# A change to a kernel

A Trainium2 kernel in raw Bass. Each change is traced through the code before it is run; then its result is given, and at the end why.

## The inputs

The reference program's inputs, by name, type and shape:

~~~text
x: float32 [16, 256, 1024]
ctx_2048: float32 [16, 256, 1024]
L0_attn_w_q: float32 [1024, 1024]
L0_attn_w_k: float32 [1024, 1024]
L0_attn_w_v: float32 [1024, 1024]
L0_attn_w_o: float32 [1024, 1024]
L0_ffn_A: float32 [8, 64, 1024]
L0_ffn_B: float32 [8, 1024, 64]
L0_ffn_Wr: float32 [8, 1024]
L0_ffn_br: float32 [8]
~~~

## The kernel

This version passes the check below. Parts that the changes do not touch are left out, as marked.

~~~python
from contextlib import ExitStack
import numpy as np
import concourse.bass as bass
from concourse import mybir
F32 = mybir.dt.float32
F16 = mybir.dt.float16
U32 = mybir.dt.uint32
MANTISSA, ONE_BITS = 0x007FFFFF, 0x3F800000
BF16 = mybir.dt.bfloat16
ALU = mybir.AluOpType
ACT = mybir.ActivationFunctionType
AX = mybir.AxisListType
P = 128
NB = 16
T = 256
NT = T // P
D = 1024
DT = D // P
H = 16
HD = D // H
NPAIR = H // 2
GROUP = 128
NG = D // GROUP
BANK = 512
NJ = 3
PVW = HD + 2
E = 8
# ... lines 28 to 48 left out
def split_product(pe, out, lhs, rhs, n_tiles, part=None, exact=None):
    for a in part or range(n_tiles):
        terms = [t for t in ((0, 1), (1, 0), (0, 0)) if a > 0 or exact is None or t[exact] == 0]
        for t in terms:
            last = pe.matmul(out, lhs(t[0], a), rhs(t[1], a), start=a == 0 and t is terms[0],
                             stop=a == n_tiles - 1 and t == (0, 0))
    return last
def half_tile(i, a):
    return a if i == 0 else DT + a - 1
def causal_scores(pe, banks, q, k, done):
    rows = [slice(HD * e, HD * e + HD) for e in range(2)]
# ... lines 60 to 63 left out
    for i, j in ((0, 1), (1, 0), (0, 0)):
        for e in range(2):
            last = pe.matmul(banks[e][:, P:3 * P], q(i, rows[e], 1), k(j, rows[e]),
                             start=(i, j) == (0, 1), stop=(i, j) == (0, 0))
            if (i, j) == (0, 0):
                last.then_inc(done, 1)
def masked_scores(dve, scores, least, bank, mask, scale, done):
    for n, cols, hidden in ((0, slice(0, P), mask[:, P:2 * P]), (1, slice(P, 3 * P), mask[:])):
        dve.tensor_tensor_reduce(scores[:, cols], bank[:, cols], hidden, scale, NO_SCORE,
                                 ALU.add, ALU.min, least[:, n:n + 1]).then_inc(done, 1)
def exponentials(act, prob, least, sums=None):
    for n, cols in enumerate((slice(0, P), slice(P, 3 * P))):
        last = act.activation(prob[:, cols], prob[:, cols], ACT.Exp, scale=-1.0,
                              bias=least[:, n:n + 1],
                              accum_out=None if sums is None else sums[:, n:n + 1])
    return last
def weights_times_values(pe, out, pT, v, h, width=HD + 1):
    for q, blocks in ((0, ((0, 0),)), (1, ((1, 0), (2, 1)))):
        for b, kt in blocks:
            for i, j in ((1, 0), (0, 1), (0, 0)):
                last = pe.matmul(out[:, q, 0:width], pT(i, b), v[:, j, kt, h, :],
# ... lines 85 to 90 stand in the diff
    with ExitStack() as st:
        def sb(name, shape, dt=F32):
            return st.enter_context(nc.sbuf_tensor(name, shape, dt))
        ident = sb("ident", [P, P])
        mask = sb("mask", [P, 2 * P])
        ps_j = [st.enter_context(nc.psum_tensor(f"ps_j{k}", [P, BANK], F32)) for k in range(NJ)]
        ps_s = [st.enter_context(nc.psum_tensor(f"ps_s{k}", [P, BANK], F32)) for k in range(2)]
        ps_t = [st.enter_context(nc.psum_tensor(f"ps_t{k}", [P, BANK], F32)) for k in range(2)]
        ps_o = st.enter_context(nc.psum_tensor("ps_o", [P, BANK], F32))
        banks = (ps_j, ps_s, ps_t, ps_o)
        consts = (ident, mask)
        with ExitStack() as tmp:
            begun = second_half_inputs(nc, tmp, "ahead",
                                       (("a_in", [P, ERT, D]), ("b_in", [P, DT, ER]),
                                        ("r_in", [E, D])))
        yT_last = st.enter_context(nc.semaphore("yT_last"))
        left = self_attention(nc, consts, banks, (w_q, w_k, w_v, w_o), rope_cos, rope_sin, x,
                              scratch, queries, A, B, Wr, br, ctx, begun, yT_last)
        second_half(nc, consts, banks, scratch, queries, ctx, begun, left, yT_last, out)
def second_half_inputs(nc, st, name, between):
    def sb(what, shape, dt=F32):
        return st.enter_context(nc.sbuf_tensor(f"{what}_{name}", shape, dt))
    kept = [sb("aT", [P, 2, DT, ER], F16), sb("bT", [P, 2, ERT, D], F16), sb("kv", [P, NT, D]),
            sb("rT", [P, 2, DT, E], F16), sb("bias", [P, E]), sb("rank_of", [P, E]),
            sb("kT", [P, 2, 2, DT, T], F16), sb("qT0", [P, NT, 2 * D], F16)]
    inner = [sb(*b) for b in between]
    return kept + [sb("v2", [P, 2, NT, 2, D], F16)] + inner
def self_attention(nc, consts, banks, mats, rope_cos, rope_sin, x, scratch, queries,
                   A, B, Wr, br, ctx, begun, yT_last):
    st = ExitStack()
    def sb(name, shape, dt=F32):
        return st.enter_context(nc.sbuf_tensor(name, shape, dt))
# ... lines 123 to 129 stand in the diff
    xT = sb("xT", [P, 2, 2, DT, T], F16)
# ... lines 131 to 137 stand in the diff
    raw = sb("raw", [P, 2, 2, T])
    qk = sb("qk", [P, 2, 2, T], F16)
    prob = sb("prob", [P, 2, 3 * P])
    halves = sb("halves", [P, 2, 2, 3 * P], F16)
    probT = sb("probT", [P, 2, 2, 3, P], F16)
    negmax = sb("negmax", [P, 2, NT])
    rinv = sb("rinv", [P, 2, NT])
    stats = sb("stats", [P, 2, 6])
    small = sb("small", [P, 8])
    minus_half, nothing = small[:, 0:1], small[:, 1:2]
    rstd, mv = small[:, 2:3], small[:, 3:5]
    parts = small[:, 5:8]
    NS = 4
    asum = sb("asum", [P, NS, NG])
# ... lines 152 to 156 left out
    high = sb("high", [P, NS, NG], F16)
    low = sb("low", [P, NS, NG])
    def staging(name, slots, pairs):
        with ExitStack() as tmp:
            return [tmp.enter_context(nc.sbuf_tensor(f"{n}_{name}", shape, dt)) for n, shape, dt in
                    (("stage", [P, slots, D], F32), ("below", [P, D], F16),
                     ("sign", [P, pairs, D], F16), ("rows", [P, pairs, NWH * P], F16))]
    first_set = staging("qkv", NS, 2)
    woT = sb("wT3", [P, NWH, D], F16)
    with ExitStack() as tmp:
        last_set = [tmp.enter_context(nc.sbuf_tensor(n, shape, dt)) for n, shape, dt in
                    (("stage_o0", [P, D], F32), ("below_o", [P, D], F16), ("sign_o", [P, D], F16),
                     ("rows_o", [P, NWH * P], F16), ("stage_o1", [P, D], F32))]
    q2T = sb("q2T", [P, 2 * DT, P], F16)
    xres = sb("xres", [P, 2, BANK])
    factor_o = sb("factor_o", [P, D])
    yT = sb("yT", [P, 2, DT, T], F16)
# ... lines 174 to 179 left out
    GP = NB * NPAIR
    SCORES, SUMS = 1, 2
# ... lines 182 to 194 left out
    GEND = GP + 4
# ... lines 196 to 216 left out
    experts = {GP: list(range(3)), GP + 1: list(range(3, 10)), GP + 2: list(range(10, NX + 4))}
# ... lines 218 to 222 left out
    for g in range(GEND):
        order += [("qk", g, 0)] if g < GP else []
# ... lines 225 to 243 left out
    q_load[GP], q_load[GP + 2] = NM - 2, NM - 1
# ... lines 245 to 259 left out
    with st:
        def sem(name):
            return st.enter_context(nc.semaphore(name))
# ... lines 263 to 297 left out
        j_free = [sem(f"j_free{k}") for k in range(NBANK)]
        raw_done = sem("raw_done")
        cos_done = sem("cos_done")
        sin_done = sem("sin_done")
        rot_done = sem("rot_done")
        qk_hi = sem("qk_hi")
        qk_done = sem("qk_done")
        s_ready = sem("s_ready")
        max_done = sem("max_done")
        exp_done = sem("exp_done")
        prob_hi = sem("prob_hi")
        prob_lo = sem("prob_lo")
        probT_in = sem("probT_in")
        x_hi = sem("x_hi")
        x_lo = sem("x_lo")
# ... lines 313 to 318 stand in the diff
        yT_in = sem("yT_in")
        ln_stat = sem("ln_stat")
        ln_pow = sem("ln_pow")
        ln_done = sem("ln_done")
        zeroed = sem("zeroed")
        block = st.enter_context(nc.Block())
        def freed(c):
            if c[0] == "qk":
                return raw_done, c[1] + 1
            k = place[c] % NBANK
            return j_free[k], len([o for o in order[k:place[c] + 1:NBANK] if o[0] != "qk"])
        def x_transposed(m):
            b = m // 2
            return xT_in[b % 2], 32 * (b // 2) + 16 * (m % 2) + 16
        def transposed(c):
# ... lines 334 to 362 left out
        def _(sp):
# ... lines 364 to 372 left out
            def load_first():
                sp.wait_ge(j_ready, ready(("qk", GP - 1, 0)))
# ... lines 375 to 428 left out
            def store_sum(m):
                for j in (0, 1):
                    sp.wait_ge(*freed(("o", m // 2, 2 * (m % 2) + j)))
                sp.dma_start(scr_t[m], tile(("q", m))).then_inc(sum_stored(m)[0], 16)
            def transpose_y(b):
                sp.wait_ge(y_lo, NPAIR * b + NPAIR)
# ... lines 435 to 452 left out
            def transpose_probabilities(g):
                sp.wait_ge(prob_lo, 2 * g + 2)
                if g > 0:
                    sp.wait_ge(o_ready, g)
# ... lines 457 to 474 left out
            for g in range(GEND):
# ... lines 476 to 487 left out
                if g < GP:
                    swap(g)
                if GP - 4 <= g < GP:
                    load_experts(*((range(2), ()), (range(2, ERT), ()), ((), range(4)),
                                   ((), range(4, DT)))[g - GP + 4])
                if g == GP:
# ... lines 494 to 496 left out
                if 0 <= g - SCORES < GP:
# ... lines 498 to 506 left out
        def _(pe):
            def claim(c):
                if place[c] >= NBANK:
                    pe.wait_ge(*freed(order[place[c] - NBANK]))
# ... lines 511 to 523 left out
            def spread_factors(c):
                to = claim(c)
                last_tile = number[2 + c[1], 4 * c[2] + 3]
                pe.wait_ge(factor_done, last_tile + 1)
                for t in range(4):
                    column = factor_vo[:, c[1], 4 * c[2] + t:4 * c[2] + t + 1]
                    last = pe.matmul(to[:, bass.ts(t, P)], column.broadcast_to([P, P]), ident[:],
                                     start=True, stop=True)
                last.then_inc(j_ready, 1)
            def scores(g):
                pe.wait_ge(qk_done, g + 1)
                if g > 0:
                    pe.wait_ge(max_done, 4 * g)
                causal_scores(pe, ps_s, lambda i, r, n: qk[r, i, 0, bass.ts(n, P)],
                              lambda i, r: qk[r, i, 1], s_ready)
            def weighted_sums(g):
                b, t = g // NPAIR, g % NPAIR
                if t % 4 == 0:
# ... lines 542 to 551 stand in the diff
                b, j = c[1], c[2]
                to = claim(c)
                pe.wait_ge(*x_transposed(2 * b + j // 2))
                if b == 0 and j < 2:
                    for t in range(4):
                        pe.wait_ge(*weights_transposed(number[2, 4 * j + t]))
                split_product(pe, to[:], lambda i, a: xT[:, b % 2, i, a, bass.ts(j // 2, P)],
                              lambda i, a: wvT[:, half_tile(i, a), bass.ts(j % 2, BANK)], DT,
                              exact=1) \
                    .then_inc(j_ready, 1)
            def out_projection(c):
                b, j = c[1], c[2]
                to = claim(c)
                pe.wait_ge(yT_in, 32 * (b + 1))
                if b == 0 and j == 0:
# ... lines 567 to 572 left out
            def expert_transposes(c):
                to = claim(("w", 0, c))
                if c < 2 * ERT:
# ... lines 576 to 578 left out
                    for a in range(4):
                        last = pe.transpose(to[:, bass.ts(a, P)],
                                            a_in[:, k, bass.ts(4 * j + a, P)], ident[:])
                elif c < 2 * ERT + DT:
                    if c == 2 * ERT:
                        pe.wait_ge(b_loaded, 16 * DT)
                    for a in range(ERT):
                        last = pe.transpose(to[:, bass.ts(a, P)],
                                            b_in[:, c - 2 * ERT, bass.ts(a, P)], ident[:])
                elif c < NX:
                    pe.wait_ge(r_loaded, 16)
                    for a in range(DT):
                        last = pe.transpose(to[:, bass.ts(a, E)],
                                            r_in[:, bass.ts(a, P)], ident[0:E, 0:E])
                else:
                    if c == NX:
                        pe.wait_ge(kv_in, 16)
                    for a in range(2):
                        for n in range(NT):
# ... lines 598 to 604 stand in the diff
            for g in range(GEND):
                if g < GP:
                    queries_and_keys(g)
                for c in spread.get(g, []):
                    spread_factors(c)
                for c in experts.get(g, []):
                    expert_transposes(c)
                if 0 <= g - SCORES < GP:
                    scores(g - SCORES)
                if 0 <= g - SUMS < GP:
                    weighted_sums(g - SUMS)
                if g in extra and extra[g][0] == "v":
                    product_of_values(extra[g])
                if g in extra and extra[g][0] == "o":
                    out_projection(extra[g])
        @block.scalar
        def _(act):
            def scaled_rows(n):
# ... lines 623 to 627 left out
                for i, scale in ((0, scaleR), (1, low)):
                    if n > NQKV:
                        act.wait_ge(*half_transposed(n - 1, i))
                    for g in range(i, NG):
                        last = act.activation(rows[:, bass.ts(half_tile(i, g), P)],
                                              sign[:, bass.ts(g, GROUP)], ACT.Copy,
                                              scale=scale[:, n % NS, g:g + 1])
                    last.then_inc(halved, 1)
            def high_ahead(c):
                act.wait_ge(j_ready, ready(("w", 0, c)))
                act.activation(halves_of(c)[0], bank_of(c), ACT.Copy, scale=factor(c)) \
                    .then_inc(ahead_hi, 1)
            def high_first_values(n):
                if n == 0:
                    act.wait_ge(kv_in, 16)
                act.activation(v2[:, 0, n, 0], kv[:, n], ACT.Copy).then_inc(first_hi, 1)
            def high_tile(c):
                act.wait_ge(ln_done, norm[c] + 1)
                if split[c] > 0:
                    act.wait_ge(*transposed(splits[split[c] - 1]))
                act.activation(xh[:, 0], tile(c), ACT.Copy).then_inc(x_hi, 1)
            def high_values(c):
                b, j = c[1], c[2]
# ... lines 651 to 657 stand in the diff
                b, t = g // NPAIR, g % NPAIR
                act.wait_ge(y_done, g + 1)
                if t == 0 and b > 0:
                    act.wait_ge(yT_in, 32 * b)
                act.activation(yh[:, :, 0, bass.ts(t, P)], y[:, g % 2], ACT.Copy).then_inc(y_hi, 1)
            def projection(g):
                act.wait_ge(j_ready, ready(("qk", g, 0)))
                if g > 1:
                    act.wait_ge(qk_done, g - 1)
                t = g % NPAIR
                if g < NPAIR:
                    act.wait_ge(factor_done, number[1, t] + 1)
                for w in range(2):
                    last = act.activation(raw[:, g % 2, w], bank(("qk", g, 0))[:, bass.ts(w, T)],
                                          ACT.Copy, scale=factor_qk[:, w, t:t + 1])
                last.then_inc(raw_done, 1)
# ... lines 674 to 685 stand in the diff
                    for i in range(2):
                        act.wait_ge(*half_transposed(4 * DT - 1, i))
                to = factor_o if c[1] else factor_v
                act.activation(to[:, bass.ts(c[2], BANK)], bank(c)[:], ACT.Copy,
                               scale=1.0 / W_SCALE).then_inc(freed(c)[0], 1)
            for n in range(len(made[-1])):
                if n < NT:
                    high_tile(splits[n])
                scaled_rows(n)
                if n == NT + 3:
                    for c in spread[-1]:
                        factor_rows(c)
            for g in range(GEND):
                if 0 <= g - SUMS - 1 < GP:
                    high_y(g - SUMS - 1)
                if g < GP:
                    projection(g)
                for n in tiles_at(g, 0):
                    scaled_rows(n)
                if g - 1 in extra and extra[g - 1][0] == "v":
                    high_values(extra[g - 1])
                if 0 <= g - SCORES < GP:
# ... lines 708 to 713 stand in the diff
                    high_ahead(c)
                for n in range(NT) if g == GP + 1 else ():
                    high_first_values(n)
                if g in split_at:
                    high_tile(split_at[g])
                for n in tiles_at(g, 2):
                    scaled_rows(n)
        @block.gpsimd
        def _(pool):
            def reciprocal_root(c):
                pool.wait_ge(ln_stat, 4 * norm[c] + 4)
                pool.tensor_tensor(rstd[:], rstd[:], minus_half[:], ALU.pow).then_inc(ln_pow, 1)
            def low_first_values(n):
                pool.wait_ge(first_hi, n + 1)
                pool.tensor_tensor(v2[:, 0, n, 1], kv[:, n], v2[:, 0, n, 0], ALU.subtract)
            def halves_of_scales(n):
                u = n % NS
                pool.wait_ge(scales_done, n + 1)
                pool.tensor_tensor(high[:, u, :], bounds[:, u, 0, :],
                                   ratio[:, u:u + 1].broadcast_to([P, NG]), ALU.mult) \
                    .then_inc(high_done, 1)
                pool.wait_ge(high_done, n + 1)
                pool.tensor_tensor(low[:, u, :], scaleR[:, u, :], high[:, u, :],
                                   ALU.subtract).then_inc(low_done, 1)
            def low_tile(c):
                pool.wait_ge(x_hi, split[c] + 1)
                pool.tensor_tensor(xh[:, 1], tile(c), xh[:, 0], ALU.subtract).then_inc(x_lo, 1)
            def low_y(g):
                pair = bass.ts(g % NPAIR, P)
                pool.wait_ge(y_hi, g + 1)
                pool.tensor_tensor(yh[:, :, 1, pair], y[:, g % 2], yh[:, :, 0, pair],
                                   ALU.subtract).then_inc(y_lo, 1)
            def low_probabilities(g):
                for e in range(2):
                    pool.wait_ge(prob_hi, 2 * g + e + 1)
                    pool.tensor_tensor(halves[:, e, 1, :], prob[:, e],
                                       halves[:, e, 0, :],
                                       ALU.subtract).then_inc(prob_lo, 1)
            for k, factor in enumerate((W_SCALE, 0.5, -0.5)):
# ... lines 753 to 761 stand in the diff
                halves_of_scales(n)
                if n == 2 * NT + 1:
                    pool.wait_ge(tables_in, 32)
                    for table in (cos, sin):
                        pool.tensor_scalar(table[:], table[:], 1.0 / W_SCALE, None, ALU.mult) \
                            .then_inc(tables_done, 1)
                if n < NT:
                    low_tile(norms[n])
                if n == 2 * NT:
                    reciprocal_root(norms[NT])
            for g in range(GEND):
                for n in tiles_at(g, 0):
                    halves_of_scales(n)
                if 0 <= g - SUMS - 1 < GP:
                    low_y(g - SUMS - 1)
# ... lines 777 to 780 left out
                if 0 <= g - SCORES < GP:
# ... lines 782 to 786 left out
                for n in range(NT) if g == GP + 1 else ():
                    low_first_values(n)
        @block.vector
        def _(dve):
            def ternary(n):
                stage, below, sign, _ = staged(n)
                m, t = tiles[n]
                u = n % NS
                w = stage.rearrange("p (g i) -> p g i", g=NG)
                def compare(to, k, side):
                    dve.tensor_tensor(to.rearrange("p (g i) -> p g i", g=NG), w,
                                      bounds[:, u, k, :].unsqueeze(2)
                                      .broadcast_to([P, NG, GROUP]), side).then_inc(compared, 1)
                dve.wait_ge(*weights_loaded(n))
                dve.tensor_reduce(asum[:, u, :], w, AX.X, ALU.add,
# ... lines 802 to 808 stand in the diff
                    bounds[:, u], asum[:, u, :].unsqueeze(1).broadcast_to([P, 3, NG]),
                    SCALE_EPS * GROUP, parts.unsqueeze(2).broadcast_to([P, 3, NG]),
                    ALU.max, ALU.mult).then_inc(scaled, 1)
                dve.wait_ge(scaled, n + 1)
                factor = (factor_qk[:, m] if m < 2 else factor_vo[:, m - 2])[:, t:t + 1]
                dve.tensor_scalar(factor.bitcast(U32), bounds[:, u, 0, 0:1].bitcast(U32),
                                  MANTISSA, ONE_BITS, ALU.bitwise_and,
                                  ALU.bitwise_or).then_inc(factor_done, 1)
                dve.wait_ge(factor_done, n + 1)
                dve.reciprocal(ratio[:, u:u + 1], factor).then_inc(ratio_done, 1)
                dve.wait_ge(ratio_done, n + 1)
                dve.tensor_scalar(scaleR[:, u, :], bounds[:, u, 0, :], ratio[:, u:u + 1], None,
                                  ALU.mult).then_inc(scales_done, 1)
                compare(below, 2, ALU.is_lt)
                before = n - 2 if n < NQKV else n - 1
# ... lines 824 to 827 left out
                dve.tensor_tensor(sign, sign, below, ALU.subtract).then_inc(signs, 1)
            def tile_stats(c):
                n, divisor = norm[c], HD ** 0.5 if c[0] == "q" else 1.0
# ... lines 831 to 835 left out
                for j in range(2):
                    if c[0] == "q":
                        dve.wait_ge(*freed(("o", c[1] // 2, 2 * (c[1] % 2) + j)))
# ... lines 839 to 843 left out
                dve.tensor_scalar(rstd[:], mv[:, 1:2], LN_EPS, divisor * divisor, ALU.add,
                                  ALU.mult).then_inc(ln_stat, 1)
            def norm_apply(c):
                dve.wait_ge(ln_pow, norm[c] + 1)
                if c[0] == "q":
                    dve.wait_ge(*sum_stored(c[1]))
                dve.tensor_scalar(tile(c), tile(c), mv[:, 0:1], rstd[:],
                                  ALU.subtract, ALU.mult).then_inc(ln_done, 1)
            def scaled_values(c):
                half = c[2] % 2
                dve.wait_ge(j_ready, ready(c))
                dve.wait_ge(*freed(("f", 0, half)))
                dve.tensor_tensor(bank(c)[:], bank(c)[:], factor_v[:, bass.ts(half, BANK)],
                                  ALU.mult).then_inc(v_scaled, 1)
            def low_values(c):
                b, j = c[1], c[2]
# ... lines 860 to 868 stand in the diff
                                         ALU.mult, ALU.subtract) \
                    .then_inc(freed(("w", 0, c))[0], 1)
            def add_projection(c):
                m = 2 * c[1] + c[2] // 2
                z = tile(("q", m))[:, bass.ts(c[2] % 2, BANK)]
                dve.wait_ge(j_ready, ready(c))
                dve.wait_ge(*freed(("f", 1, c[2] % 2)))
                dve.tensor_tensor(bank(c)[:], bank(c)[:], factor_o[:, bass.ts(c[2] % 2, BANK)],
                                  ALU.mult).then_inc(out_scaled, 1)
                dve.wait_ge(*sum_loaded(m))
                dve.wait_ge(out_scaled, 4 * c[1] + c[2] + 1)
                dve.tensor_tensor(z, bank(c)[:], z, ALU.add).then_inc(freed(c)[0], 1)
            def maxima(g):
                for e in range(2):
                    dve.wait_ge(s_ready, 2 * g + e + 1)
                    if g > 0:
                        dve.wait_ge(prob_lo, 2 * g + e - 1)
                    masked_scores(dve, prob[:, e], negmax[:, e], ps_s[e], mask, -HD ** -0.5,
                                  max_done)
            def rotated(g):
                z = raw[:, g % 2]
                dve.wait_ge(swapped[g % 2], 64 * (g // 2 + 1))
                dve.tensor_tensor(z, z, cos[:].unsqueeze(1).broadcast_to([P, 2, T]), ALU.mult) \
                    .then_inc(cos_done, 1)
                dve.tensor_tensor(swp[:], swp[:], sin[:].unsqueeze(1).broadcast_to([P, 2, T]),
                                  ALU.mult).then_inc(sin_done, 1)
                dve.wait_ge(sin_done, g + 1)
                dve.wait_ge(cos_done, g + 1)
                dve.tensor_tensor(z, z, swp[:], ALU.add).then_inc(rot_done, 1)
                dve.wait_ge(rot_done, g + 1)
                if g > 0:
                    dve.wait_ge(s_ready, 2 * g)
                dve.tensor_copy(qk[:, 0], z).then_inc(qk_hi, 1)
                dve.wait_ge(qk_hi, g + 1)
# ... lines 903 to 916 stand in the diff
                if n < NT:
                    norm_apply(norms[n])
                if n < NT - 1:
                    tile_stats(norms[n + 1])
                if n == 2 * NT:
                    tile_stats(stats_at[-1])
            dve.wait_ge(consts_done, IDENT_DONE)
            dve.wait_ge(tables_done, 2)
            for g in range(GEND):
                for n in tiles_at(g, 0):
                    ternary(n)
                if 0 <= g - SCORES < GP:
                    rotated(g - SCORES)
                if g - 1 in extra and extra[g - 1][0] == "v":
# ... lines 931 to 939 left out
                if 0 <= g - SCORES < GP:
# ... lines 941 to 943 left out
                for c in experts.get(g, []) if g < GP + 2 else []:
                    low_ahead(c)
                if 0 <= g - SUMS < GP:
                    normalised(g - SUMS)
                for c in experts.get(g, []) if g == GP + 2 else []:
# ... lines 949 to 952 left out
def second_half(nc, consts, banks, scratch, queries, ctx, begun, left, yT_last, out):
    ident, mask = consts
    ps_j, ps_s, ps_t, ps_ob = banks
    ps_j = ps_j + ps_t
    NBANK = len(ps_j)
    ps_o = ps_ob[:, 0:2 * NT * PVW].rearrange("p (e n d) -> p e n d", e=2, n=NT)
    ps_l = ps_ob[:, 2 * NT * PVW:2 * NT * PVW + NT * E].rearrange("p (n e) -> p n e", n=NT)
    st = ExitStack()
    def sb(name, shape, dt=F32):
        return st.enter_context(nc.sbuf_tensor(name, shape, dt))
    def sem(name):
        return st.enter_context(nc.semaphore(name))
# ... lines 965 to 968 left out
    GP = NB * NPAIR
    SUMS = 3
# ... lines 971 to 1005 left out
    with st:
        aT, bT, kv, rT, bias, rank_of, kT, qT0, v = begun[0:9]
        qT1, x1, x2_0, hg = second_half_inputs(
            nc, st, "kept", (("qT1", [P, NT, 2 * D], F16), ("x1", [P, 2, NT, D]),
# ... lines 1010 to 1015 left out
        prob = sb("prob2", [P, 2, 2, 3 * P])
        halves = sb("halves2", [P, 2, 2, 2, 3 * P], F16)
        probT = sb("probT2", [P, 2, 2, 2, 3, P], F16)
        negmax = sb("negmax2", [P, 2, 2, NT])
        rinv = sb("rinv2", [P, 2, NT])
        psums = sb("psums", [P, SUMS + 1, 2, NT])
# ... lines 1022 to 1040 left out
        x3T = sb("x3T", [P, 2, DT, T], F16)
        x2 = [x2_0, x2_1, sb("x2_2", [P, NT, D])]
        hT = sb("hT", [P, 2, NT, ERT, P], F16)
        q_last = sb("q_last", [P, NT, D])
        qh_last = sb("qh_last", [P, NT, 2, D], F16)
# ... lines 1046 to 1065 left out
        exp_done = sem("exp_done2")
# ... lines 1067 to 1069 left out
        o_ready = sem("o_ready2")
        recip_done = sem("recip_done2")
        y_done = sem("y_done2")
# ... lines 1073 to 1081 left out
        zeroed = sem("zeroed2")
# ... lines 1083 to 1087 left out
        def freed(c):
            return j_free[place[c] % NBANK], place[c] // NBANK + 1
# ... lines 1090 to 1096 left out
        def _(sp):
            def transpose_probabilities(g):
                sp.wait_ge(prob_lo, g + 1)
                if g > 1:
                    sp.wait_ge(o_ready, g - 1)
# ... lines 1102 to 1105 left out
            def store(f):
                if f < NB - 1:
                    for j in range(4):
                        sp.wait_ge(*freed(("e", f, j)))
                    sp.dma_start(out_t[f], x2[f % 3][:]).then_inc(out_done[f % 3], 16)
                else:
                    for j in range(4):
                        cols = bass.ts(j % 2, BANK)
                        sp.wait_ge(*freed(("e", f, j)))
# ... lines 1115 to 1121 left out
            def store_sum(n):
                for j in (2 * n, 2 * n + 1):
                    sp.wait_ge(*freed(("o", NB - 1, j)))
                sp.dma_start(x_t[NB - 1][:, n], sums[n]).then_inc(sums_out, 16)
            def transpose_keys(b, n):
                sp.wait_ge(v_done, 2 * (b - 1) + n + 1)
                if b > 1:
                    sp.wait_ge(s_ready, H * (b - 1))
# ... lines 1130 to 1134 left out
            for g in range(GP):
# ... lines 1136 to 1145 left out
                if s == 2 and b + 2 < NB:
                    if b > 0:
                        sp.wait_ge(s_ready, H * b)
# ... lines 1149 to 1163 left out
        def _(pe):
            def claim(c):
                if place[c] >= NBANK:
                    pe.wait_ge(*freed(order[place[c] - NBANK]))
                return bank(c)
            def transposes(src, c):
                to = claim(c)
                for a in range(2):
                    for n in range(NT):
                        last = pe.transpose(to[:, bass.ts(a * NT + n, P)],
                                            src[:, n, bass.ts(2 * c[2] + a, P)], ident[:])
                last.then_inc(j_ready, 1)
# ... lines 1176 to 1189 left out
            def weighted_sums(g):
# ... lines 1191 to 1193 left out
                if g > 0:
                    pe.wait_ge(y_done, g)
                pe.wait_ge(*transposed(g))
                for e in range(2):
                    last = weights_times_values(pe, ps_o[:, e],
                                                lambda i, k: probT[:, g % 2, e, i, k],
                                                v[:, b % 2].rearrange(
                                                    "p n i (h d) -> p i n h d", d=HD),
                                                2 * t + e, HD)
                last.then_inc(o_ready, 1)
            def logits(f):
                pe.wait_ge(*freed(("x", f, 3)))
                pe.wait_ge(y_done, min(NPAIR * (f + 2) - 1 - SUMS, GP))
                for n in range(NT):
                    last = split_product(pe, ps_l[:, n],
                                         lambda i, a: x3T[:, i, a, bass.ts(n, P)],
                                         lambda i, a: rT[:, i, a, :], DT)
                last.then_inc(l_ready, 1)
            def hidden(f, n, part):
                to = claim(("h", f, n)) if part is FIRST else bank(("h", f, n))
                last = split_product(pe, to[:], lambda i, a: x3T[:, i, a, bass.ts(n, P)],
                                     lambda i, a: aT[:, i, a, :], DT, part)
                if part is SECOND:
                    last.then_inc(j_ready, 1)
            def hidden_transposes(f, n):
                to = claim(("t", f, n))
                pe.wait_ge(*freed(("h", f, n)))
                for a in range(ERT):
                    last = pe.transpose(to[:, bass.ts(a, P)], hg[:, n, bass.ts(a, P)], ident[:])
                last.then_inc(j_ready, 1)
            def expert_out(f, j):
                n, half = j // 2, j % 2
                to = claim(("e", f, j))
                pe.wait_ge(*freed(("t", f, n)))
# ... lines 1228 to 1230 left out
            def out_projection(j, a):
# ... lines 1232 to 1234 left out
                last = split_product(pe, to[:], lambda i, a: yT[:, i, a, bass.ts(j // 2, P)],
                                     lambda i, a: woT[:, half_tile(i, a), bass.ts(j % 2, BANK)],
                                     DT, (a,), exact=1)
                if a == DT - 1:
                    last.then_inc(out_ready, 1)
            for g in range(GEND):
                if g < GP:
# ... lines 1242 to 1244 left out
                if 0 <= g - SUMS < GP:
                    weighted_sums(g - SUMS)
# ... lines 1247 to 1259 left out
        def _(act):
            def high(dst, c):
                act.wait_ge(j_ready, ready(c))
                act.activation(dst, bank(c)[:], ACT.Copy).then_inc(hi_done, 1)
# ... lines 1264 to 1270 left out
            def values(b, n):
                act.wait_ge(ctx_in, 16 * b)
                if b > 1:
                    act.wait_ge(o_ready, NPAIR * (b - 1))
                act.activation(v[:, b % 2, n, 0], kv[:, n], ACT.Copy).then_inc(v_hi, 1)
# ... lines 1276 to 1285 left out
            def probabilities(g):
                for e in range(2):
                    act.wait_ge(max_done, 4 * g + 2 * e + 2)
                    if g > SUMS:
                        act.wait_ge(recip_done, g - SUMS)
                    exponentials(act, prob[:, g % 2, e], negmax[:, g % 2, e],
                                 psums[:, g % (SUMS + 1), e]).then_inc(exp_done, 1)
                act.wait_ge(exp_done, 2 * g + 2)
                if g > 1:
                    act.wait_ge(*transposed(g - 2))
                act.activation(halves[:, g % 2, :, 0, :], prob[:, g % 2], ACT.Copy) \
                    .then_inc(prob_hi, 1)
            def high_last_queries(n):
                act.wait_ge(q_norm, n + 1)
                act.activation(qh_last[:, n, 0], q_last[:, n], ACT.Copy).then_inc(q_hi, 1)
            for g in range(GEND):
# ... lines 1302 to 1306 left out
                if g < GP:
# ... lines 1308 to 1317 left out
        def _(pool):
            def reciprocal_root(n):
# ... lines 1320 to 1323 left out
                pool.tensor_tensor(offset[:], minus_mean[:], rstd[:], ALU.mult) \
                    .then_inc(ln_pow, 1)
            def values(b, n):
                pool.wait_ge(v_hi, 2 * b + n - 1)
                pool.tensor_tensor(v[:, b % 2, n, 1], kv[:, n], v[:, b % 2, n, 0],
                                   ALU.subtract).then_inc(v_done, 1)
            def residual(g):
# ... lines 1331 to 1333 left out
                pool.wait_ge(y_done, g + 1)
                pair = bass.ts(t, P)
                pool.tensor_tensor(x2[b % 3][:, :, pair], x2[b % 3][:, :, pair],
                                   x1[:, b % 2, :, pair], ALU.add).then_inc(x2_done, 1)
            def low_probabilities(g):
                pool.wait_ge(prob_hi, g + 1)
                pool.tensor_tensor(halves[:, g % 2, :, 1, :], prob[:, g % 2],
                                   halves[:, g % 2, :, 0, :], ALU.subtract).then_inc(prob_lo, 1)
            pool.memset(minus_half[:], -0.5).then_inc(zeroed, 1)
            for e in range(E):
                pool.memset(rank_of[:, e:e + 1], float(E - e)).then_inc(zeroed, 1)
            pool.wait_ge(zeroed, 1 + E)
# ... lines 1346 to 1349 left out
            def low_last_queries(n):
                pool.wait_ge(q_hi, n + 1)
                pool.tensor_tensor(qh_last[:, n, 1], q_last[:, n], qh_last[:, n, 0],
                                   ALU.subtract).then_inc(q_lo, 1)
            for g in range(GEND):
# ... lines 1355 to 1359 left out
                if 0 <= g - SUMS < GP:
                    residual(g - SUMS)
                if g < GP:
# ... lines 1363 to 1368 left out
        def _(dve):
# ... lines 1370 to 1373 left out
            def norm_sums(n):
# ... lines 1375 to 1381 left out
                dve.tensor_scalar(rstd[:], mv[:, :, 1], LN_EPS, None, ALU.add) \
                    .then_inc(ln_stat, 1)
                dve.tensor_scalar(minus_mean[:], mv[:, :, 0], -1.0, None, ALU.mult) \
                    .then_inc(ln_stat, 1)
            def low(dst, hi, c):
                dve.wait_ge(hi_done, halves_done(c))
                src = bank(c)[:].rearrange("p (a n) -> p a n", a=hi.shape[1])
                dve.tensor_tensor(dst, src, hi, ALU.subtract).then_inc(freed(c)[0], 1)
# ... lines 1390 to 1392 left out
            def add_expert_out(f, j):
# ... lines 1394 to 1396 left out
                dve.scalar_tensor_tensor(z, bank(c)[:], 1.0 / (E_SCALE * R), z,
                                         ALU.mult, ALU.add).then_inc(freed(c)[0], 1)
            def biased_logits(f):
                dve.wait_ge(l_ready, f + 1)
                if NPAIR * (f + 2) - 1 - SUMS < GP:
                    dve.wait_ge(o_ready, NPAIR * (f + 2) - SUMS)
                dve.scalar_tensor_tensor(
                    logit[:], ps_l, 1.0 / E_SCALE,
                    bias[:].unsqueeze(1).broadcast_to([P, NT, E]),
                    ALU.mult, ALU.add).then_inc(l_read, 1)
            def gate_first(f):
# ... lines 1408 to 1410 left out
                dve.tensor_tensor(gap[:], logit[:], top[:].unsqueeze(2).broadcast_to([P, NT, E]),
                                  ALU.subtract).then_inc(gating, 1)
                dve.wait_ge(gating, 7 * f + 2)
                if f == 0:
                    dve.wait_ge(zeroed, 1 + E)
                dve.scalar_tensor_tensor(rank[:], gap[:], 0.0,
                                         rank_of[:].unsqueeze(1).broadcast_to([P, NT, E]),
                                         ALU.is_equal, ALU.mult).then_inc(gating, 1)
                dve.wait_ge(gating, 7 * f + 3)
                dve.tensor_reduce(best[:], rank[:], AX.X, ALU.max).then_inc(gating, 1)
            def gate_second(f):
                dve.wait_ge(gap_exp, f + 1)
                dve.tensor_reduce(total[:], gexp[:], AX.X, ALU.add).then_inc(gating, 1)
                dve.wait_ge(gating, 7 * f + 5)
                dve.reciprocal(weight[:], total[:]).then_inc(gating, 1)
                dve.tensor_tensor(onehot[:], rank[:], best[:].unsqueeze(2).broadcast_to([P, NT, E]),
                                  ALU.is_equal).then_inc(gating, 1)
                dve.wait_ge(gating, 7 * f + 7)
                dve.scalar_tensor_tensor(gate[:], onehot[:], 1.0 / E_SCALE,
                                         weight[:].unsqueeze(2).broadcast_to([P, NT, E]),
                                         ALU.mult, ALU.mult).then_inc(gate_done, 1)
            def gated(f, n):
# ... lines 1433 to 1436 left out
                dve.tensor_tensor(hg[:, n].rearrange("p (e r) -> p e r", e=E),
                                  bank(c)[:].rearrange("p (e r) -> p e r", e=E),
                                  gate[:, n].unsqueeze(2).broadcast_to([P, E, R]),
                                  ALU.mult).then_inc(freed(c)[0], 1)
            def maxima(g):
                for e in range(2):
# ... lines 1443 to 1445 left out
                    masked_scores(dve, prob[:, g % 2, e], negmax[:, g % 2, e], ps_s[e], mask,
                                  -1.0, max_done)
            def normalised(g):
                b, t = g // NPAIR, g % NPAIR
                dve.wait_ge(o_ready, g + 1)
                dve.reciprocal(rinv[:], psums[:, g % (SUMS + 1)]).then_inc(recip_done, 1)
                if t == 0 and b > 2:
                    dve.wait_ge(out_done[b % 3], 16 * (b // 3))
                dve.wait_ge(recip_done, g + 1)
                dve.tensor_tensor(
                    x2[b % 3][:, :, bass.ts(t, P)].rearrange("p n (e d) -> p e n d", e=2),
                    ps_o[:, :, :, 0:HD],
                    rinv[:].unsqueeze(3).broadcast_to([P, 2, NT, HD]),
                    ALU.mult).then_inc(y_done, 1)
            def last_stats():
# ... lines 1461 to 1470 left out
                dve.tensor_scalar(q_rstd[:], q_mv[:, :, 1], LN_EPS, float(HD), ALU.add,
                                  ALU.mult).then_inc(q_stat, 1)
            def last_queries(n):
                dve.wait_ge(q_pow, 1)
                dve.tensor_scalar(q_last[:, n], x1[:, (NB - 1) % 2, n], q_mv[:, n, 0:1],
                                  q_rstd[:, n:n + 1], ALU.subtract, ALU.mult).then_inc(q_norm, 1)
            def add_projection(j):
# ... lines 1478 to 1480 left out
                dve.tensor_tensor(bank(c)[:], bank(c)[:], factor_o[:, bass.ts(j % 2, BANK)],
                                  ALU.mult).then_inc(out_scaled, 1)
                dve.wait_ge(out_scaled, j + 1)
                dve.tensor_tensor(z, bank(c)[:], z, ALU.add).then_inc(freed(c)[0], 1)
            for g in range(GEND):
                r, s = g // NPAIR, g % NPAIR
                if g < GP:
# ... lines 1488 to 1492 left out
                if 0 <= g - SUMS < GP:
                    normalised(g - SUMS)
# ... lines 1495 to 1518 left out
def rope_tables():
    half = HD // 2
# ... lines 1521 to 1541 left out
~~~

## The check

Each version is built for the chip and then run in the instruction-level simulator with its race detector on. The run must end, and the outputs must be finite and agree with the reference within bounds. A version can fail by a data race, a semaphore race, a deadlock, NaN or inf, wrong values, a read of memory that it has not written, or a refusal by the build. The simulator fills memory that was never written with NaN and refuses most reads of bytes that still belong to an earlier tile. The race detector takes semaphore waits and drains, with what follows from them, as order. Queue order serves between TensorE's matmuls and transposes, except in the row-tile case below; on another engine it does not order a compute instruction's write after an earlier compute instruction's read, whatever the distance. It also counts as data races, when nothing orders them, two engines on one PSUM bank and 32-partition quadrant, reads included; two matmuls from different row tiles of one tiling mode into one bank and quadrant; and two Pool instructions in which different Q7 cores both read or both write the same 16 partitions, the cores being counted from each operand's start partition. A wait on an engine's compute instruction covers its earlier compute instructions. Most reads of SBUF or PSUM bytes last written under another tensor's name are refused, padding included.

## Change 1, to the kernel above

~~~diff
--- before.py
+++ after.py
@@ -85,6 +85,13 @@
                                  start=(i, j) == (1, 0) and kt == 0,
                                  stop=(i, j) == (0, 0) and b == blocks[-1][0])
     return last
+def weights_times_halves(pe, out, pT, v, h):
+    for q, blocks in ((0, ((0, 0),)), (1, ((1, 0), (2, 1)))):
+        for b, kt in blocks:
+            pe.matmul(out[:, q], pT(0, b), v[:, :, kt, h, :], start=kt == 0, stop=False)
+            last = pe.matmul(out[:, q, 0, :], pT(1, b), v[:, 0, kt, h, :],
+                             start=False, stop=b == blocks[-1][0])
+    return last
 def program(nc, x, ctx, w_q, w_k, w_v, w_o, A, B, Wr, br, rope_cos, rope_sin, out):
     scratch = nc.dram_tensor("after_self_attention", (NB, T, D), F32, kind="Internal").ap()
     queries = nc.dram_tensor("queries", (NB, NT, P, 2 * D), F16, kind="Internal").ap()
@@ -123,7 +130,7 @@
     ident, mask = consts
     ps_j, ps_s, ps_t, ps_ob = banks
     ps_j = ps_j + ps_t
-    ps_o = ps_ob[:, 0:2 * NT * PVW].rearrange("p (e n d) -> p e n d", e=2, n=NT)
+    ps_o = ps_ob[:].rearrange("p (e n i d) -> p e n i d", e=2, n=NT, i=2)
     NBANK = len(ps_j)
     aT, bT, kv, rT, bias, rank_of, kT, qT0, v2, a_in, b_in, r_in = begun
     wqT, wkT, wvT = [sb(f"wT{m}", [P, NWH, D], F16) for m in range(3)]
@@ -131,7 +138,9 @@
     cos = sb("cos", [P, T])
     sin = sb("sin", [P, T])
     swp = sb("swp", [P, 2, T])
-    v = sb("v", [P, 2, NT, H, HD + 1], F16)
+    v = sb("v", [P, 2, NT, H, HD], F16)
+    psums = sb("psums1", [P, 2, 2, NT])
+    sb("unused1", [P, 24])
     xh = sb("xh", [P, 2, D], F16)
     y = sb("y", [P, 2, NT, P])
     yh = sb("yh", [P, NT, 2, D], F16)
@@ -313,6 +322,8 @@
         v_hi = sem("v_hi")
         o_ready = sem("o_ready")
         recip_done = sem("recip_done")
+        side_out = sem("side_out")
+        o_added = sem("o_added")
         y_done = sem("y_done")
         y_hi = sem("y_hi")
         y_lo = sem("y_lo")
@@ -542,10 +553,10 @@
                     for j in (t // 4, t // 4 + 2):
                         pe.wait_ge(*freed(("v", b, j)))
                 if g > 0:
-                    pe.wait_ge(y_done, g)
+                    pe.wait_ge(o_added, g)
                 pe.wait_ge(probT_in, 16 * (g + 1))
                 for e in range(2):
-                    last = weights_times_values(pe, ps_o[:, e],
+                    last = weights_times_halves(pe, ps_o[:, e],
                                                 lambda i, k: probT[:, e, i, k], v, 2 * t + e)
                 last.then_inc(o_ready, 1)
             def product_of_values(c):
@@ -598,7 +609,7 @@
                             last = pe.transpose(to[:, bass.ts(a * NT + n, P)],
                                                 kv[:, n, bass.ts(2 * (c - NX) + a, P)], ident[:])
                 last.then_inc(j_ready, 1)
-            pe.wait_ge(zeroed, 6)
+            pe.wait_ge(zeroed, 4)
             pe.wait_ge(consts_done, IDENT_DONE)
             for c in spread[-1]:
                 spread_factors(c)
@@ -651,7 +662,7 @@
                 act.wait_ge(v_scaled, values.index(c) + 1)
                 if b > 0:
                     act.wait_ge(o_ready, NPAIR * (b - 1) + 4 * (j % 2) + 4)
-                act.activation(v[:, 0, j // 2, bass.ts(j % 2, H // 2), 0:HD],
+                act.activation(v[:, 0, j // 2, bass.ts(j % 2, H // 2), :],
                                bank(c)[:].rearrange("p (h d) -> p h d", d=HD),
                                ACT.Copy).then_inc(v_hi, 1)
             def high_y(g):
@@ -674,12 +685,21 @@
             def probabilities(g):
                 for e in range(2):
                     act.wait_ge(max_done, 4 * g + 2 * e + 2)
-                    exponentials(act, prob[:, e], negmax[:, e]).then_inc(exp_done, 1)
+                    if g > 1:
+                        act.wait_ge(recip_done, g - 1)
+                    exponentials(act, prob[:, e], negmax[:, e], psums[:, g % 2, e]) \
+                        .then_inc(exp_done, 1)
                     act.wait_ge(exp_done, 2 * g + e + 1)
                     if g > 0:
                         act.wait_ge(probT_in, 16 * g)
                     act.activation(halves[:, e, 0, :], prob[:, e], ACT.Copy) \
                         .then_inc(prob_hi, 1)
+            def second_side(g):
+                act.wait_ge(o_ready, g + 1)
+                if g > 1:
+                    act.wait_ge(y_lo, g - 1)
+                act.activation(y[:, g % 2].rearrange("p n (e d) -> p e n d", e=2),
+                               ps_o[:, :, :, 1, :], ACT.Copy).then_inc(side_out, 1)
             def factor_rows(c):
                 act.wait_ge(j_ready, ready(c))
                 if c == ("f", 1, 0):
@@ -708,6 +728,8 @@
                     probabilities(g - SCORES)
                 for n in tiles_at(g, 1):
                     scaled_rows(n)
+                if 0 <= g - SUMS < GP:
+                    second_side(g - SUMS)
                 for c in spread.get(g, []):
                     factor_rows(c)
                 for c in experts.get(g, []):
@@ -753,9 +775,7 @@
                 pool.memset(parts[:, k:k + 1], factor / GROUP).then_inc(zeroed, 1)
             make_identity(pool, ident, mask, consts_done)
             pool.memset(minus_half[:], -0.5).then_inc(zeroed, 1)
-            pool.memset(v[:, 0, :, :, HD:HD + 1], 1.0).then_inc(zeroed, 1)
-            pool.memset(v[:, 1, :, :, HD:HD + 1], 0.0).then_inc(zeroed, 1)
-            pool.wait_ge(zeroed, 6)
+            pool.wait_ge(zeroed, 4)
             for n in range(len(made[-1])):
                 if n < NT:
                     reciprocal_root(norms[n])
@@ -802,7 +822,7 @@
                                   apply_absolute_value=True).then_inc(summed, 1)
                 dve.wait_ge(summed, n + 1)
                 if n == 0:
-                    dve.wait_ge(zeroed, 6)
+                    dve.wait_ge(zeroed, 4)
                 if n >= NS:
                     dve.wait_ge(halved, 2 * (n - NS) + 2)
                 dve.scalar_tensor_tensor(
@@ -860,9 +880,9 @@
                 heads = bass.ts(j % 2, H // 2)
                 dve.wait_ge(v_hi, values.index(c) + 1)
                 dve.tensor_tensor(
-                    v[:, 1, j // 2, heads, 0:HD],
+                    v[:, 1, j // 2, heads, :],
                     bank(c)[:].rearrange("p (h d) -> p h d", d=HD),
-                    v[:, 0, j // 2, heads, 0:HD], ALU.subtract).then_inc(freed(c)[0], 1)
+                    v[:, 0, j // 2, heads, :], ALU.subtract).then_inc(freed(c)[0], 1)
             def low_ahead(c):
                 dve.wait_ge(ahead_hi, c + 1)
                 dve.scalar_tensor_tensor(halves_of(c)[1], bank_of(c), factor(c), halves_of(c)[0],
@@ -903,14 +923,15 @@
                 dve.tensor_tensor(qk[:, 1], z, qk[:, 0], ALU.subtract).then_inc(qk_done, 1)
             def normalised(g):
                 dve.wait_ge(o_ready, g + 1)
-                dve.reciprocal(rinv[:], ps_o[:, :, :, HD]).then_inc(recip_done, 1)
-                if g > 1:
-                    dve.wait_ge(y_lo, g - 1)
+                dve.reciprocal(rinv[:], psums[:, g % 2]).then_inc(recip_done, 1)
+                z = y[:, g % 2].rearrange("p n (e d) -> p e n d", e=2)
+                dve.wait_ge(side_out, g + 1)
+                dve.tensor_tensor(z, ps_o[:, :, :, 0, :], z, ALU.add) \
+                    .then_inc(o_added, 1)
                 dve.wait_ge(recip_done, g + 1)
-                dve.tensor_tensor(
-                    y[:, g % 2].rearrange("p n (e d) -> p e n d", e=2),
-                    ps_o[:, :, :, 0:HD], rinv[:].unsqueeze(3).broadcast_to([P, 2, NT, HD]),
-                    ALU.mult).then_inc(y_done, 1)
+                dve.wait_ge(o_added, g + 1)
+                dve.tensor_tensor(z, z, rinv[:].unsqueeze(3).broadcast_to([P, 2, NT, HD]),
+                                  ALU.mult).then_inc(y_done, 1)
             tile_stats(norms[0])
             for n in range(len(made[-1])):
                 ternary(n)
~~~

### Trace

1. The hunks, in order.
   - New `weights_times_halves`: two matmuls per block, into `out[:, q]` and `out[:, q, 0, :]`.
   - `ps_o` becomes the whole bank, viewed `(e n i d)`.
   - `v` loses its column of ones; `psums1` and `unused1` are added.
   - New semaphores `side_out` and `o_added`.
   - PE `weighted_sums` waits `o_added` instead of `y_done`.
   - `zeroed` goes from 6 to 4 in PE, Pool and DVE; two Pool memsets go.
   - ACT `high_values` and DVE `low_values` write all of `v`'s last dim.
   - ACT `probabilities` writes `psums`; the new `second_side` copies side 1 of `ps_o` into `y`, and is placed after the `tiles_at(g, 1)` loop and before `factor_rows` and `high_ahead`.
   - DVE `normalised` takes the reciprocal of `psums`, adds side 0, then multiplies in place.

2. Shapes. `ps_o` is 2·2·2·64 = 512 fp32, exactly one bank. `out[:, q]` is [P, 2, 64] and `v[:, :, kt, h, :]` is [P, 2, 64], so 128 columns match. `v` went from 2·2·16·65·2 = 8320 bytes to 8192; `psums1` takes 32 and `unused1` 96, which adds back the 128. No growth.

3. Accumulation. Does a later `start` destroy an earlier sum? For each e, q=0 starts and finishes, then q=1 starts at kt=0. The Trainium skill's PSUM page says the first matmul of a group clears bits over the bank and quadrants written, not data. The q=0 group is finished by then, so its data stays. In q=1, block (1,0) sets the bits of both sides, `pT(1, b)` adds on side 0, and block (2,1) adds on both. Side 0 holds hi·hi + lo·hi and side 1 holds hi·lo. Side 1 never gets a `stop`; that page gives the last flag no effect. The values are right.

4. Counts. `zeroed` now gets three from `parts` and one from `minus_half`, which is 4. The old 6 was that plus the two removed memsets. Consistent. Every byte of `v` is written by `high_values` and `low_values`, whose 0:HD slice was already the whole of the new row.

5. `psums`. Who writes it before the reciprocal? `exponentials` writes columns 0 and 1 for each e; `o_ready` of g follows the probability transposes, which follow the exps. Reuse at g waits `recip_done` ≥ g−1, which is the reciprocal of g−2. Ordered.

6. PSUM bank of `ps_o`. ACT reads after `o_ready`; DVE reads after `side_out`; PE writes the next sums after `o_added`. No two engines meet there. `y[:, g % 2]` is rewritten after `y_lo` ≥ g−1, which covers `low_y(g-2)` and, through `y_hi`, `high_y(g-2)`. The in-place add and multiply are separated by waits on `side_out` and `o_added`.

7. `rinv`. PE used to wait `y_done`, which ordered the reciprocal of g after the multiply of g−1. Now PE waits only `o_added`. What orders them? For g up to GP−2, `rotated(g+1)` in DVE trip g+2 lies between and waits `rot_done` of a DVE instruction issued after that multiply, which covers it. For g = GP−1 the trip is GP+1, where `rotated` no longer runs (g − SCORES = GP). The printed lines there show no DVE self-wait before `normalised(GP-1)`. A write after a read may therefore be unordered at that one trip; step 10 shows whether it is reached.

8. Progress in a middle trip, loop index 10. ACT: `high_y(7)`, `projection(10)`, `probabilities(9)`, `second_side(8)`. `second_side(8)` waits `o_ready` ≥ 9, from PE `weighted_sums(8)` in PE trip 10, and `y_lo` ≥ 7, from Pool trip 9. PE needs `o_added` ≥ 8, from DVE trip 9, which needs `side_out` 8 from ACT trip 9. `scores(9)` needs DVE `rotated(9)`, which precedes `normalised(8)`. No printed cycle. Whether any hidden DVE `ternary` call of trip 10 sits after `normalised` while ACT's slot-1 `scaled_rows` waits on it cannot be told, since those lines are left out.

9. The tail trips. Is anything after `second_side` on ACT needed by PE before its `weighted_sums`? PE's order in a trip is `expert_transposes`, then `scores`, then `weighted_sums`. ACT's is `second_side`, then `high_ahead`. DVE's is `low_ahead` (for g < GP+2), then `normalised`.
   - Trip GP: `range(3)`, so 3 tiles in 5 banks (`ps_j + ps_t`, 3 + 2). Their claims reach back to other uses, and none needs a later tile of the same batch. `weighted_sums(GP-2)` is reached, `second_side(GP-2)` passes, and `high_ahead(0..2)` follows.
   - Trip GP+1: `range(3, 10)`, so 7 tiles, each claimed in turn, with no other claim between them in that loop. `claim` waits `freed(order[place[c] - NBANK])`. With places in issue order, tile 8 takes the bank of tile 3. The lines that build `order` are left out, but 7 tiles over 5 banks must reuse a bank within the batch, and a bank's next user has to wait for its previous one.

10. Following tile 8 in trip GP+1.
   - PE: `claim(("w", 0, 8))` waits for `j_free` of tile 3, incremented by DVE `low_ahead(3)`.
   - DVE: `low_ahead(3)` has `dve.wait_ge(ahead_hi, c + 1)`, i.e. 4.
   - ACT: `ahead_hi` 4 comes from `high_ahead(3)`, in ACT trip GP+1, behind `second_side(g - SUMS)`. With SUMS = 2, g − SUMS = GP−1, which is below GP, so `second_side(GP-1)` runs first. It has `act.wait_ge(o_ready, g + 1)`, i.e. GP.
   - PE: the increment that brings `o_ready` to GP is the last line of `weighted_sums(GP-1)`, in PE trip GP+1, behind `expert_transposes(3..9)`.
   
   So PE waits on DVE, DVE on ACT, and ACT on a later PE instruction. The PSUM page calls the ScalarE and VectorE queues strict FIFO, and TensorE's matmuls keep program order, so no queue passes its blocked wait.

11. Why did the earlier version clear this? Its ACT trip GP+1 had no wait on `o_ready` before `high_ahead`: `probabilities` is off there (GP+1 − SCORES = GP), so ACT drained tiles 3 onward while PE was still transposing. The new block's position removes that freedom.

12. Does trip GP+2 repeat it? There g − SUMS = GP, so neither `second_side` nor `weighted_sums` runs. The cycle belongs to GP+1 alone. In it DVE stays in `low_ahead` of that trip, so the unordered `rinv` write of step 7, behind it, never executes.

13. Weighing. The arithmetic, counts, space and PSUM sharing hold. The cycle of step 10 does not depend on timing, and it comes before the possible `rinv` race. The forecast is a hang near the end of the self-attention, with PE in tile 8's claim, DVE in `low_ahead(3)` and ACT in `second_side(GP-1)`.

Verdict before the run: it deadlocks (chance of passing: 4 in 100).

### Result

The version deadlocked.

~~~text
DeadlockException: Deadlock detected!
simulate(): machine quiescent with 18 timeline(s) still parked — deadlock:
  core 0 I-14751: parked on SemWait { wait: SyncWait { sync_type: semaphore, id: 154, ant_name: Some("j_free4"), wait_mode: sem_ge_imm, wait_value: Some(28), wait_reg: None }, receive_overhead_ns: 12 }
  core 0 I-18757: parked on SemWait { wait: SyncWait { sync_type: semaphore, id: 170, ant_name: Some("o_ready"), wait_mode: sem_ge_imm, wait_value: Some(128), wait_reg: None }, receive_overhead_ns: 4 }
  core 0 I-1877: parked on SemWait { wait: SyncWait { sync_type: semaphore, id: 168, ant_name: Some("x_lo"), wait_mode: sem_ge_imm, wait_value: Some(62), wait_reg: None }, receive_overhead_ns: 0 }
  core 0 I-19964: parked on SemWait { wait: SyncWait { sync_type: semaphore, id: 167, ant_name: Some("x_hi"), wait_mode: sem_ge_imm, wait_value: Some(62), wait_reg: None }, receive_overhead_ns: 35 }
  core 0 I-25166: parked on SemWait { wait: SyncWait { sync_type: semaphore, id: 134, ant_name: Some("ahead_hi"), wait_mode: sem_ge_imm, wait_value: Some(4), wait_reg: None }, receive_overhead_ns: 7 }
[cut]
~~~

## Trying a fix

Step 10 found this cycle: "o_ready" 128 is GP, the wait in `second_side(GP-1)`; "ahead_hi" 4 is `low_ahead(3)`'s; "j_free4" 28 is likely tile 8's claim. The cut message names no engines. `high_ahead` must precede `second_side`; moving only that loop leaves trips before GP unchanged.

~~~diff
--- before.py
+++ after.py
@@ -729,10 +729,10 @@
                 for n in tiles_at(g, 1):
                     scaled_rows(n)
+                for c in experts.get(g, []):
+                    high_ahead(c)
                 if 0 <= g - SUMS < GP:
                     second_side(g - SUMS)
                 for c in spread.get(g, []):
                     factor_rows(c)
-                for c in experts.get(g, []):
-                    high_ahead(c)
                 for n in range(NT) if g == GP + 1 else ():
                     high_first_values(n)
~~~

Tiles 3 to 9 now drain before ACT waits for `o_ready` GP, so PE reaches `weighted_sums(GP-1)`. Counts and space stay. The `rinv` write of step 7 now executes; the claim of a bank freed by `low_ahead(3)` or a later tile likely orders it, since that DVE instruction follows the previous multiply and PE's `o_ready` follows the claim. The hand-over of `ps_o` to the second half is the remaining risk, so a pass is likely. Chance of passing: 85 in 100.

The patched version passed the check.

The run confirms that the cycle is gone and that `rinv` raises no race; the patched version was not run on a chip. The patch cures the fault. It gives up letting `second_side` go ahead of `high_ahead` in trips GP and GP+1, although only GP+1 had the cycle. Tile 8 and the bank freed for it remain guesses at the left-out `order`. No other printed place needs mending.

## Why change 1 failed

The wait for an increment must not stand, on an in-order engine, ahead of work that the increment itself needs.

A chip would hang too (not run): the code's semaphore waits form the cycle, and the Trainium skill's PSUM page calls the ScalarE and VectorE queues strict FIFO and keeps matmuls in program order.

The trace in hindsight. Step 10 decided it.

Step 7 is false in "A write after a read may therefore be unordered at that one trip". Ahead of `normalised(GP-1)` in that trip DVE runs `low_ahead(3)`, which waits `ahead_hi` at 4. ACT makes that increment in `high_ahead(3)`, after `high_y(GP-2)` has waited `y_done` at GP−1, which is the multiply of GP−2. These lines are all printed, so this order does not rest on the left-out `order`. Steps 12 and 13 repeat the error in "the unordered `rinv` write" and "the possible `rinv` race". The patched version reaches that write and passes.

The tile-to-bank pairing in steps 9 and 10 rested on the left-out `order`. The doubt in step 8 about a hidden `ternary` call closes with the patched version's pass.

To carry over. When a new wait goes onto an in-order engine, trace every trip in which it runs, the last ones included: check whether the awaited increment sits behind a claim of a bank whose release needs work queued behind the new wait. The largest batch alone does not show it: trip GP+2 has more tiles than GP+1, but `second_side` does not run there.
